# A change to a kernel

A Trainium2 kernel in raw Bass. Each change is traced through the code before it is run; then its result is given, and at the end why.

## The inputs

From the reference program:

~~~python
kernel_name = 'mk_decoder_postln_d2_seqx_r8_93bd35'
~~~

The reference program's inputs, by name, type and shape:

~~~text
x: float32 [32, 100, 256]
ctx_2048: float32 [32, 1444, 256]
mask_BxS2_bk0: bool [32, 1444]
L0_attn_ln_g: float32 [256]
L0_attn_ln_b: float32 [256]
L0_attn_Wq: float32 [256, 256]
L0_attn_bq: float32 [256]
L0_attn_Wk: float32 [256, 256]
L0_attn_bk: float32 [256]
L0_attn_Wv: float32 [256, 256]
L0_attn_bv: float32 [256]
L0_attn_Wo: float32 [256, 256]
L0_attn_bo: float32 [256]
L0_ffn_Wg: float32 [8, 256, 256]
L0_ffn_Wu: float32 [8, 256, 256]
L0_ffn_Wd: float32 [8, 256, 256]
L0_ffn_Wr: float32 [256, 8]
L0_ffn_temperature: float32 [1]
L1_attn_wq: float32 [256, 256]
L1_attn_bq: float32 [256]
L1_attn_wk: float32 [256, 256]
L1_attn_bk: float32 [256]
L1_attn_wv: float32 [256, 256]
L1_attn_bv: float32 [256]
L1_attn_wp: float32 [256, 256]
L1_attn_bp: float32 [256]
L1_ffn_w_gate: int8 [256, 1024]
L1_ffn_w_up: int8 [256, 1024]
L1_ffn_w_down: int8 [1024, 256]
L1_ffn_s_gate: float32 [1024]
L1_ffn_s_up: float32 [1024]
L1_ffn_s_down: float32 [256]
~~~

## The kernel

This version passes the check below. Parts that the changes do not touch are left out, as marked.

~~~python
import concourse.bass as bass
from concourse import mybir
from contextlib import ExitStack
F32 = mybir.dt.float32
BF16 = mybir.dt.bfloat16
U8 = mybir.dt.uint8
I8 = mybir.dt.int8
ALU = mybir.AluOpType
ACT = mybir.ActivationFunctionType
AX = mybir.AxisListType
BATCH, SEQ, DIM, HEADS = 32, 100, 256, 16
HD = DIM // HEADS
KD = DIM // 128
HPB = 128 // HD
CTX = 1444
# ... lines 16 to 19 left out
BANK = 512
# ... lines 21 to 25 left out
    def sbuf(self, name, shape, dt=F32):
        return self.stack.enter_context(self.nc.sbuf_tensor(f"{self.prefix}_{name}", shape, dt))
    def psum(self, name, shape, dt=F32):
        return self.stack.enter_context(self.nc.psum_tensor(f"{self.prefix}_{name}", shape, dt))
    def sem(self, name):
        sem = self.nc.alloc_semaphore(f"{self.prefix}_{name}")
        self.sems.append(sem)
        return sem
# ... lines 34 to 37 left out
def after(engine, sem, count):
    if not isinstance(count, int) or count > 0:
        engine.wait_ge(sem, count)
class Chain:
    def __init__(self, engine, sem):
        self.engine, self.sem, self.origin, self.n = engine, sem, 0, 0
# ... lines 44 to 49 left out
def self_attention_pass(nc, prefix, x_tokens, x_dram, ident, minus_half, wq, bq, wk, bk, wv, bv, wo, bo, ln_g, ln_b):
    pre_norm = ln_g is not None
    with ExitStack() as stack:
        mem = Memory(nc, stack, prefix)
# ... lines 54 to 85 left out
        score_ps = mem.psum("score_ps", [128, 4, BANK])
# ... lines 87 to 102 left out
        attended, mixed_ready = mem.sem("attended"), mem.sem("mixed_ready")
        mixed_turned, mixed_t_ready = mem.sem("mixed_turned"), mem.sem("mixed_t_ready")
        projected, x_bias_ready = mem.sem("projected"), mem.sem("x_bias_ready")
        summed_done, var_ready, rstd_ready, x_new = (mem.sem("summed_done"), mem.sem("var_ready"),
                                                     mem.sem("rstd_ready"), mem.sem("x_new"))
# ... lines 108 to 111 left out
        with nc.Block() as block:
# ... lines 113 to 130 left out
            def _(pool):
# ... lines 132 to 151 left out
                def residual_bias(i):
                    after(pool, summed_done, i)
# ... lines 154 to 159 left out
                def values(i):
                    pool.wait_ge(v_copied, i + 1)
                    after(pool, attended, i)
# ... lines 163 to 165 left out
                def step(i, back=True, ahead=True):
                    if back:
                        residual_bias(i - 2)
                    if ahead:
                        norm_power(i + 1)
                    if back:
                        final_power(i - 2)
                    values(i)
                norm_power(0)
                step(0, back=False)
                step(1, back=False)
                with pool.Fori(2, BATCH - 1) as i:
# ... lines 178 to 183 left out
            def _(act):
# ... lines 185 to 196 left out
                def turned_copy(i, t):
                    act.wait_ge(turned, TURNS * i + t + 1)
                    if t == 0:
                        after(act, attended, i)
# ... lines 201 to 207 left out
                def step(i):
                    queries(i)
                    values_copy(i)
                    turned_copy(i - 1, 0)
                    turned_copy(i - 1, 1)
                    exponentials(i)
# ... lines 214 to 217 left out
                with act.Fori(2, BATCH) as i:
# ... lines 219 to 222 left out
            def _(pe):
# ... lines 224 to 231 left out
                def project(i):
                    pe.wait_ge(xt_ready, i + 1)
                    after(pe, turned_copied, TURNS * (i - 1) if not isinstance(i, int) or i >= 1 else 0)
# ... lines 235 to 246 left out
                def scores(i):
# ... lines 248 to 250 left out
                    for b in range(4):
                        k, half = b // 2, b % 2
                        nc.tensor.matmul(score_ps[0:SEQ, b, 0:4 * SEQ], q_t[:, k, :],
                                         k_heads[:, k, 4 * half:4 * half + 4, :], start=True, stop=False)
                        last = nc.tensor.matmul(score_ps[0:SEQ, b, 0:4 * SEQ], ident_bf[0:SEQ, 0:SEQ], causal[:, :],
                                                start=False, stop=True)
                    last.then_inc(scores_done, 1)
                def turn_probs(i, t):
                    if t == 0:
                        pe.wait_ge(probs_ready, i + 1)
                        pe.wait_ge(v_copied, BATCH if isinstance(i, int) and i == BATCH - 1 else i + 2)
                    else:
                        pe.wait_ge(turned_copied, TURNS * i + t)
                    for h in range(HT):
                        last = nc.tensor.transpose(turn_ps[0:SEQ, h // 4, (h % 4) * SEQ:(h % 4 + 1) * SEQ],
                                                   probs[:, HT * t + h, :], ident[0:SEQ, 0:SEQ])
                    last.then_inc(turned, 1)
                def attend(i):
                    pe.wait_ge(turned_copied, TURNS * (i + 1))
                    pe.wait_ge(v_ready, i + 1)
                    after(pe, summed_done, i)
                    for h in range(HEADS):
                        last = nc.tensor.matmul(out_ps[0:SEQ, (HD + 1) * h:(HD + 1) * (h + 1)], probs_t[:, h, :],
                                                v_ones[:, h, :], start=True, stop=True)
                    last.then_inc(attended, 1)
# ... lines 276 to 287 left out
                def step(i, back=True, ahead=True):
                    project(i)
                    if back:
                        turn_mixed(i - 2)
                    scores(i)
                    if back:
                        project_out(i - 2)
                    turn_probs(i - 1, 0)
                    if ahead:
                        turn_x(i + 1)
                    turn_probs(i - 1, 1)
                    attend(i - 1)
# ... lines 300 to 303 left out
                step(1, back=False)
                with pe.Fori(2, BATCH - 1) as i:
# ... lines 306 to 309 left out
                turn_probs(BATCH - 1, 0)
                turn_probs(BATCH - 1, 1)
                attend(BATCH - 1)
# ... lines 313 to 315 left out
            def _(dve):
# ... lines 317 to 344 left out
                def keys(i):
# ... lines 346 to 355 left out
                def shift_scores(i):
                    dve.wait_ge(scores_done, i + 1)
                    view = score_ps[0:SEQ, :, 0:4 * SEQ].rearrange("q b (h k) -> q b h k", h=4)
# ... lines 359 to 364 left out
                def normalize(i):
                    dve.wait_ge(attended, i + 1)
# ... lines 367 to 377 left out
                def residual_norm(i):
                    dve.wait_ge(projected, i + 1)
                    dve.wait_ge(x_bias_ready, i + 1)
                    nc.vector.tensor_tensor(out=summed[:, :], in0=out_ps[0:SEQ, 0:DIM], in1=x_bias[:, :],
                                            op=ALU.add).then_inc(summed_done, 1)
                    dve.wait_ge(summed_done, i + 1)
                    nc.vector.bn_stats(stats[:, :], summed[:, :])
                    dve.drain()
                    chain(nc.vector.bn_aggr(mean_var[:, :], stats[:, :]))
                    nc.vector.tensor_scalar_add(var_eps[:, :], mean_var[:, 1:2], LN_EPS).then_inc(var_ready, 1)
                    dve.wait_ge(rstd_ready, i + 1)
                    nc.vector.tensor_scalar(x_tokens[:, i, :], summed[:, :], mean_var[:, 0:1], rstd[:, 0:1],
                                            ALU.subtract, ALU.mult).then_inc(x_new, 1)
                def links_before(i):
                    first = isinstance(i, int) and i == 1
                    return NORM_LINKS * (i + 1) + i + (i - 1) + (0 if first else i - 2)
                def step(i, back=True, ahead=True):
                    chain.begin(links_before(i))
                    keys(i)
                    if back:
                        mixed_copy(i - 2)
                    if ahead:
                        norm_before(i + 1)
                    shift_scores(i)
                    if back:
                        residual_norm(i - 2)
                    if ahead:
                        x_turned(i + 1)
                    normalize(i - 1)
                    assert chain.n == 2 + (1 if back else 0) + (NORM_LINKS if ahead else 0)
# ... lines 408 to 410 left out
                keys(0)
# ... lines 412 to 414 left out
                step(1, back=False)
                with dve.Fori(2, BATCH - 1) as i:
# ... lines 417 to 420 left out
                residual_norm(BATCH - 2)
                normalize(BATCH - 1)
                mixed_copy(BATCH - 1)
                residual_norm(BATCH - 1)
                dve.wait_ge(x_new, BATCH)
def load_pass(nc, prefix, x_tokens, source):
    with ExitStack() as stack:
        mem = Memory(nc, stack, prefix)
# ... lines 429 to 437 left out
        mem = Memory(nc, stack, prefix)
# ... lines 439 to 447 left out
        mem = Memory(nc, stack, "const")
# ... lines 449 to 458 left out
def experts_pass(nc, x_tokens, ident, minus_half, wg, wu, wd, wr, temperature):
# ... lines 460 to 466 left out
    with ExitStack() as stack:
        mem = Memory(nc, stack, "moe")
# ... lines 469 to 502 left out
        var_ready, rstd_ready, x_new = mem.sem("var_ready"), mem.sem("rstd_ready"), mem.sem("x_new")
        temp_ready, rows_ready = mem.sem("temp_ready"), mem.sem("rows_ready")
        WEIGHTS = 16 * 5
        with nc.Block() as block:
# ... lines 507 to 515 left out
            def _(pool):
# ... lines 517 to 521 left out
                with pool.Fori(0, GROUPS) as g:
# ... lines 523 to 527 left out
            def _(act):
# ... lines 529 to 538 left out
                def step(g):
                    act.wait_ge(logits_done, g + 1)
                    nc.scalar.activation(tanh_z[:, :, :],
                                         xt_ps[0:SEQ, 0, TOK:TOK + GROUP * EXPERTS].rearrange("s (r e) -> s r e", r=GROUP),
                                         ACT.Tanh, scale=half_inv_temp[:, 0:1]).then_inc(router_tanh, 1)
                    gate_tanh(g, 0)
                    act.wait_ge(distance_ready, g + 1)
                    nc.scalar.activation(narrow[:, :, :], dist[:, :, :], ACT.Exp, scale=-1.0 / 0.1)
                    nc.scalar.activation(wide[:, :, :], dist[:, :, :], ACT.Exp, scale=-1.0 / 0.3).then_inc(router_exp, 1)
                    for u in range(1, UNITS):
                        gate_tanh(g, u)
                step(0)
                with act.Fori(1, GROUPS) as g:
                    step(g)
            @block.tensor
            def _(pe):
# ... lines 555 to 600 left out
                with pe.Fori(1, GROUPS) as g:
                    step(g)
            @block.vector
            def _(dve):
# ... lines 605 to 676 left out
                def layer_norm(g):
# ... lines 678 to 689 left out
                    last.then_inc(x_new, 1)
                def step(g):
                    chain.begin(1 + g * LINKS)
                    gather_rows(g)
                    dve.wait_ge(xt_done, g + 1)
                    after(dve, gate_up_done, UNITS * g)
                    nc.vector.tensor_copy(x_t[:, :, :], xt_ps[:, :, 0:TOK]).then_inc(xt_ready, 1)
                    distances(g)
                    hidden(g, 0)
                    route(g)
                    hidden(g, 1)
                    for e in range(1, EXPERTS):
                        for f in range(FT):
                            hidden(g, FT * e + f)
                        add_expert(g, e - 1)
                    add_expert(g, EXPERTS - 1)
                    layer_norm(g)
                    assert chain.n == LINKS
                step(0)
                with dve.Fori(1, GROUPS) as g:
                    step(g)
                dve.wait_ge(x_new, GROUPS)
def quantized_ffn_pass(nc, x_tokens, ident, minus_half, w_gate, w_up, w_down, s_gate, s_up, s_down):
# ... lines 713 to 715 left out
    with ExitStack() as stack:
        mem = Memory(nc, stack, "qffn")
        packed = mem.sbuf("packed", [128, KD, INTER // 4], mybir.dt.int32)
        packed_up = mem.sbuf("packed_up", [128, KD, INTER // 4], mybir.dt.int32)
        packed_down = mem.sbuf("packed_down", [128, FT, DIM // 4], mybir.dt.int32)
# ... lines 721 to 747 left out
        var_ready, rstd_ready, x_new = mem.sem("var_ready"), mem.sem("rstd_ready"), mem.sem("x_new")
        WEIGHTS = 16 * 6
        with nc.Block() as block:
# ... lines 751 to 761 left out
            def _(pool):
                with pool.Fori(0, GROUPS) as g:
# ... lines 764 to 768 left out
            def _(act):
# ... lines 770 to 780 left out
                def step(g):
                    for u in range(FT):
                        gate_tanh(g, u)
                step(0)
                with act.Fori(1, GROUPS) as g:
                    step(g)
            @block.tensor
            def _(pe):
# ... lines 789 to 819 left out
                with pe.Fori(1, GROUPS) as g:
                    step(g)
            @block.vector
            def _(dve):
# ... lines 824 to 842 left out
                def step(g):
# ... lines 844 to 870 left out
                    last.then_inc(x_new, 1)
                    assert chain.n == LINKS
                step(0)
                with dve.Fori(1, GROUPS) as g:
                    step(g)
                dve.wait_ge(x_new, GROUPS)
TILES = 12
TILE = 120
LAST = CTX - (TILES - 1) * TILE
FOUR = 4
CHUNKS = TILES // FOUR
def tile_rows(t):
    return LAST if t == TILES - 1 else TILE
def chunk_columns(c):
    return c * FOUR * TILE, sum(tile_rows(t) for t in range(FOUR * c, FOUR * c + FOUR))
def load_context(engine, destination, ctx_row, arrived):
    body = (TILES - 1) * TILE
    engine.dma_start(destination[0:TILE, 0:TILES - 1, :],
                     ctx_row[0:body].rearrange("(p t) d -> p t d", t=TILES - 1)).then_inc(arrived, 16)
    engine.dma_start(destination[0:LAST, TILES - 1, :], ctx_row[body:CTX]).then_inc(arrived, 16)
# ... lines 891 to 905 stand in the diff
        part_max = mem.sbuf("part_max", [SEQ, 2])
        row_max = mem.sbuf("row_max", [SEQ, 1])
        neg_max = mem.sbuf("neg_max", [SEQ, 1])
        any_key = mem.sbuf("any_key", [SEQ, 1])
        part_sum = mem.sbuf("part_sum", [SEQ, 2])
        inv_sum = mem.sbuf("inv_sum", [SEQ, 1])
        factor = mem.sbuf("factor", [SEQ, 1])
        summed = mem.sbuf("summed", [SEQ, DIM])
        stats = mem.sbuf("stats", [SEQ, 6])
        mean_var = mem.sbuf("mean_var", [SEQ, 2])
        var_eps = mem.sbuf("var_eps", [SEQ, 1])
        rstd = mem.sbuf("rstd", [SEQ, 1])
        turn_ps = mem.psum("turn_ps", [128, 2, BANK])
# ... lines 919 to 926 stand in the diff
        copied_dve, copied_act = mem.sem("copied_dve"), mem.sem("copied_act")
        scores_done, max_ready, probs_ready = mem.sem("scores_done"), mem.sem("max_ready"), mem.sem("probs_ready")
        probs_turned, probs_copied, attended = mem.sem("probs_turned"), mem.sem("probs_copied"), mem.sem("attended")
        summed_done, var_ready, rstd_ready, x_new = (mem.sem("summed_done"), mem.sem("var_ready"),
                                                     mem.sem("rstd_ready"), mem.sem("x_new"))
        DVE_TURNS, ACT_TURNS = (TURNS + 1) // 2, TURNS // 2
        def turn_bank(p, u):
            return turn_ps[:, (TURNS * p + u) % 2, :]
        def previous_copied(engine, b, u):
            back = u - 2
            row = b if back >= 0 else b - 1
            back %= TURNS
            if back % 2 == 0:
# ... lines 940 to 976 stand in the diff
                    act.wait_ge(turned, TURNS * b + u + 1)
                    if u == 1:
# ... lines 979 to 985 stand in the diff
                    after(act, probs_turned, CHUNKS * b)
                    body = 2 * FOUR * TILE
                    nc.scalar.activation(probs[:, 0:body].rearrange("q (c k) -> q c k", c=2),
                                         score_ps[0:SEQ, 0:2, 0:FOUR * TILE], ACT.Exp, bias=neg_max[:, 0:1],
                                         scale=SCALE, accum_out=part_sum[:, 0:1])
                    nc.scalar.activation(probs[:, body:CTX], score_ps[0:SEQ, 2, 0:CTX - body], ACT.Exp,
                                         bias=neg_max[:, 0:1], scale=SCALE,
                                         accum_out=part_sum[:, 1:2]).then_inc(probs_ready, 1)
                def probs_copy(b, p, c):
                    act.wait_ge(probs_turned, CHUNKS * b + c + 1)
                    if c == 0:
                        after(act, attended, b)
                    bank = probs_ps[:, (CHUNKS * p + c) % 2, :]
                    full = FOUR if c < CHUNKS - 1 else FOUR - 1
                    last = nc.scalar.activation(probs_t[0:TILE, FOUR * c:FOUR * c + full, :],
                                                bank[0:TILE, 0:full * SEQ].rearrange("k (t q) -> k t q", t=full), ACT.Copy)
                    if full < FOUR:
                        last = nc.scalar.activation(probs_t[0:LAST, TILES - 1, :], bank[0:LAST, full * SEQ:FOUR * SEQ],
                                                    ACT.Copy)
                    last.then_inc(probs_copied, 1)
                def step(b, p):
# ... lines 1007 to 1023 stand in the diff
                def turn(b, p, j, u):
                    if u == 0:
                        pe.wait_ge(x_row_ready, b + 1)
                    if u == 1:
                        pe.wait_ge(keys_in[p], 32 * (j + 1))
                    previous_copied(pe, b, u)
                    bank = turn_bank(p, u)
                    if u == 0:
                        for k in range(KD):
                            last = nc.tensor.transpose(bank[:, k * SEQ:(k + 1) * SEQ],
                                                       x_row[p][:, k * 128:(k + 1) * 128], ident[0:SEQ, 0:SEQ])
                    else:
                        k, c = (u - 1) // CHUNKS, (u - 1) % CHUNKS
                        for n in range(FOUR):
                            t = FOUR * c + n
                            rows = tile_rows(t)
                            last = nc.tensor.transpose(bank[:, n * TILE:n * TILE + rows],
                                                       keys[p][0:rows, t, k * 128:(k + 1) * 128], ident[0:rows, 0:rows])
                    last.then_inc(turned, 1)
                def scores(b, p):
                    pe.wait_ge(mask_ready, b + 1)
                    pe.wait_ge(copied_dve, DVE_TURNS * (b + 1))
                    pe.wait_ge(copied_act, ACT_TURNS * (b + 1))
# ... lines 1047 to 1057 stand in the diff
                        pe.wait_ge(probs_ready, b + 1)
                    after(pe, probs_copied, CHUNKS * b + c - 1 if not isinstance(b, int) or CHUNKS * b + c >= 1 else 0)
                    bank = probs_ps[:, (CHUNKS * p + c) % 2, :]
                    for n in range(FOUR):
                        t = FOUR * c + n
                        rows = tile_rows(t)
                        last = nc.tensor.transpose(bank[0:rows, n * SEQ:(n + 1) * SEQ],
                                                   probs[:, t * TILE:t * TILE + rows], ident[0:SEQ, 0:SEQ])
                    last.then_inc(probs_turned, 1)
                def attend(b, p):
                    pe.wait_ge(probs_copied, CHUNKS * (b + 1))
                    after(pe, summed_done, b)
                    for t in range(TILES):
                        rows = tile_rows(t)
                        last = nc.tensor.matmul(out_ps[0:SEQ, 0:DIM], probs_t[0:rows, t, :], keys[p][0:rows, t, :],
                                                start=(t == 0), stop=(t == TILES - 1))
                    last.then_inc(attended, 1)
                def step(b, p, j):
# ... lines 1076 to 1094 stand in the diff
                FRONT_LINKS, BACK_LINKS = 2, 4
                def turn_copy(b, p, u):
                    dve.wait_ge(turned, TURNS * b + u + 1)
                    if u <= 2:
                        after(dve, scores_done, b)
                    bank = turn_bank(p, u)
                    if u == 0:
                        last = nc.vector.tensor_copy(x_t[:, :, :], bank[:, 0:KD * SEQ].rearrange("p (k s) -> p k s", k=KD))
# ... lines 1103 to 1109 stand in the diff
                    after(dve, scores_done, b - 1 if not isinstance(b, int) or b >= 1 else 0)
# ... lines 1111 to 1119 stand in the diff
                    after(dve, probs_ready, b)
                    nc.vector.tensor_reduce(part_max[:, 0:1], score_ps[0:SEQ, 0:2, 0:FOUR * TILE], AX.XY, ALU.max)
                    chain(nc.vector.tensor_reduce(part_max[:, 1:2], score_ps[0:SEQ, 2, 0:CTX - 2 * FOUR * TILE], AX.X, ALU.max))
                    chain(nc.vector.tensor_tensor(out=row_max[:, :], in0=part_max[:, 0:1], in1=part_max[:, 1:2], op=ALU.max))
                    nc.vector.tensor_scalar(neg_max[:, :], row_max[:, :], -SCALE, None, ALU.mult).then_inc(max_ready, 1)
                def sums(b):
                    dve.wait_ge(probs_ready, b + 1)
                    nc.vector.tensor_scalar(any_key[:, :], row_max[:, :], HIDDEN / 2, None, ALU.is_gt)
                    chain(nc.vector.tensor_tensor(out=inv_sum[:, :], in0=part_sum[:, 0:1], in1=part_sum[:, 1:2], op=ALU.add))
                    chain(nc.vector.reciprocal(inv_sum[:, :], inv_sum[:, :]))
                    chain(nc.vector.tensor_tensor(out=factor[:, :], in0=inv_sum[:, :], in1=any_key[:, :], op=ALU.mult))
                def residual_norm(b, p):
                    dve.wait_ge(attended, b + 1)
                    nc.vector.scalar_tensor_tensor(out=summed[:, :], in0=out_ps[0:SEQ, 0:DIM], scalar=factor[:, 0:1],
                                                   in1=x_row[p][:, :], op0=ALU.mult, op1=ALU.add).then_inc(summed_done, 1)
                    dve.wait_ge(summed_done, b + 1)
                    nc.vector.bn_stats(stats[:, :], summed[:, :])
# ... lines 1137 to 1167 stand in the diff
    PARTS_K = (0, 1, 2, 0, 1, 0)
    STACK = len(PARTS_Q) * HD
    ROWS = STACK + 3
    SCALE = float(HD) ** -0.5
    HIDDEN_SCORE = -10000.0
    REACH = CTX - SEQ - (TILES - 1) * TILE
    FOUR_Q = FOUR * SEQ
    VALUE = HD + 1
    KEY_UNITS = KD * CHUNKS
    HH = HEADS // 2
    MAX_CHUNK = 482
    HIDES_AT = (TILES - 1) * TILE - (CHUNKS - 1) * MAX_CHUNK
    NEG_ROW = STACK
    FULL = 128
    KEY_COLUMNS = (TILES - 1) * TILE + FULL
# ... lines 1183 to 1188 left out
    def unit_plan(b):
        kept = UNITS
        if isinstance(b, int) and b < 2:
            kept = [x for x in kept if x[0] != "out" and (b > 0 or x != ("neg", 3, 1))]
        if isinstance(b, int) and b == LAST_ROW:
            kept = [x for x in kept if x[0] in ("out", "hidden", "neg") or x == ("query", 4, 1)]
        return [(kind, s, n, at) for at, (kind, s, n) in enumerate(kept)]
    def units_of(b):
        return len(unit_plan(b))
    parts_dram = nc.dram_tensor("key_parts", (2, KD, 3, 128, CTX), BF16, kind="Internal").ap()
    with ExitStack() as stack:
        mem = Memory(nc, stack, "cross")
        keys = [mem.sbuf(f"keys{p}", [LAST, TILES, DIM]) for p in range(2)]
        values = [mem.sbuf(f"values{p}", [LAST, TILES, VALUE_COLUMNS]) for p in range(2)]
        parts = mem.sbuf("parts", [128, 3, KD, CTX], BF16)
        rest = mem.sbuf("rest", [128, 2, FOUR * TILE + LAST - TILE])
# ... lines 1205 to 1217 left out
        probs = mem.sbuf("probs", [LAST, 2, CHUNKS, FOUR_Q])
# ... lines 1219 to 1229 left out
        hides = mem.sbuf("hides", [LAST, SEQ])
        hides_bf = mem.sbuf("hides_bf", [LAST, SEQ], BF16)
# ... lines 1232 to 1239 left out
        keys_in = [mem.sem(f"keys_in{p}") for p in range(2)]
# ... lines 1241 to 1258 left out
        def number(x):
            return isinstance(x, int)
        def rows_before(n, back):
            return max(n - back, 0) if number(n) else n - back
# ... lines 1263 to 1272 left out
        with nc.Block() as block:
            @block.sync
            def _(sp):
                def load_keys(n, p):
# ... lines 1277 to 1279 left out
                    load_context(sp, keys[p], ctx[n], keys_in[p])
# ... lines 1281 to 1289 left out
                def stack_keys(n, p, j, k):
# ... lines 1291 to 1296 left out
                    for block_row, part in enumerate(PARTS_K):
                        sp.dma_start(key_op[p][HD * block_row:HD * (block_row + 1), HH * k:HH * (k + 1), 0:CTX],
# ... lines 1299 to 1302 left out
                def step(b, p, j):
                    prepare = not number(b) or b < LAST_ROW
                    if not number(b) or b >= 2:
                        store(b - 2)
                    if not number(b) or b >= 1:
                        load_residual(b - 1)
                    if prepare:
                        load_queries(b + 1)
                    if not number(b) or b + 2 <= LAST_ROW:
                        load_keys(b + 2, p)
                    if prepare:
                        write_parts(b + 1, 1 - p, 0)
                        write_parts(b + 1, 1 - p, 1)
                        stack_keys(b + 1, 1 - p, j + p, 0)
                    if prepare:
                        stack_keys(b + 1, 1 - p, j + p, 1)
# ... lines 1319 to 1326 left out
                with sp.Fori(1, BATCH // 2 - 1) as j:
# ... lines 1328 to 1336 left out
            def _(pool):
# ... lines 1338 to 1350 left out
                for p in range(2):
                    chain(nc.gpsimd.memset(values[p][:, :, :], 1.0))
                    chain(nc.gpsimd.memset(key_op[p][STACK:ROWS, :, 0:CTX], 1.0))
                    chain(nc.gpsimd.memset(key_op[p][:, :, CTX:KEY_COLUMNS], 1.0))
# ... lines 1355 to 1362 left out
                def copy_values(b, p, j):
                    pool.wait_ge(keys_in[p], 32 * (j + 1))
                    after(pool, applied, HEADS * rows_before(b, 1))
                    plain(head_values(p)[0:TILE, 0:TILES - 1, :, 0:HD],
                          keys[p][0:TILE, 0:TILES - 1, :].rearrange("k t (h e) -> k t h e", h=HEADS))
                    plain(head_values(p)[:, TILES - 1, :, 0:HD],
                          keys[p][:, TILES - 1, :].rearrange("k (h e) -> k h e", h=HEADS)).then_inc(values_ready, 1)
                def low_parts(n, u, before):
                    k, c = u // CHUNKS, u % CHUNKS
                    at, width = chunk_columns(c)
                    pool.wait_ge(turn_free, before + 1)
                    chain(plain(parts[:, 1, k, at:at + width], rest[:, u % 2, 0:width]))
                    nc.gpsimd.tensor_tensor(out=parts[:, 2, k, at:at + width], in0=rest[:, u % 2, 0:width],
                                            in1=parts[:, 1, k, at:at + width], op=ALU.subtract).then_inc(low_ready, 1)
# ... lines 1377 to 1392 left out
                def step(b, p, j):
                    copy_values(b, p, j)
                    if not number(b) or b >= 2:
                        power(b - 2)
                    for kind, s, n, at in unit_plan(b):
                        if kind == "key":
                            low_parts(b + 1, n, first_unit(b) + at)
                        if kind == "key" and n == 1:
                            split_queries(b + 1)
# ... lines 1402 to 1413 left out
                with pool.Fori(1, BATCH // 2 - 1) as j:
# ... lines 1415 to 1421 left out
            def _(act):
                act.wait_ge(consts_ready, CONSTS)
                def hi_part(n, p, j, u):
                    k, c = u // CHUNKS, u % CHUNKS
                    at, width = chunk_columns(c)
# ... lines 1427 to 1429 left out
                    nc.scalar.activation(parts[:, 0, k, at:at + width], turn_ps[:, 0:width], ACT.Copy).then_inc(hi_ready, 1)
# ... lines 1431 to 1437 left out
                def neg_copy(r, p, half):
                    act.wait_ge(neg_turned, 2 * r + half + 1)
                    at = slice(HH * half, HH * (half + 1))
                    nc.scalar.activation(query_op[p][NEG_ROW:ROWS, at, :],
# ... lines 1442 to 1453 left out
                def exponentials(r, h):
# ... lines 1455 to 1459 left out
                    nc.scalar.activation(probs[:, h % 2, :, :], prob_ps[0:LAST, :, 0:FOUR_Q], ACT.Exp,
# ... lines 1461 to 1465 left out
                def step(b, p, j):
                    plan = {s: (kind, n) for kind, s, n, _ in unit_plan(b)}
                    if not number(b) or b >= 2:
                        copy_out(b - 2)
                    for s in range(HEADS):
                        if not number(b) or b >= 1:
                            exponentials(b - 1, s)
                        kind, n = plan.get(s, (None, 0))
                        if kind == "key":
                            hi_part(b + 1, 1 - p, j + p, n)
                        if kind == "hidden":
                            hidden_values(b, p)
                        if kind == "query":
                            query_copy(b if n == 1 else b + 1, p if n == 1 else 1 - p, n)
                        if kind == "neg":
                            neg_copy(b - n, 1 - p if n == 1 else p, n)
                        if s == 4 and (not number(b) or b >= 1):
                            hidden_probability(b - 1, 1 - p)
# ... lines 1484 to 1488 left out
                with act.Fori(1, BATCH // 2 - 1) as j:
# ... lines 1490 to 1501 left out
            def _(pe):
                pe.wait_ge(consts_ready, CONSTS)
                def turn_keys(n, p, j, u, before):
                    k, c = u // CHUNKS, u % CHUNKS
                    if u == 0:
                        pe.wait_ge(keys_in[p], 32 * (j + 1))
                    after(pe, turn_free, before)
                    for i in range(FOUR):
                        t = FOUR * c + i
                        rows = tile_rows(t)
                        last = nc.tensor.transpose(turn_ps[:, i * TILE:i * TILE + rows],
                                                   keys[p][0:rows, t, k * 128:(k + 1) * 128], ident[0:rows, 0:rows])
                    last.then_inc(key_turned, 1)
                def turn_queries(n, half, before):
                    pe.wait_ge(q_parts_ready, n + 1)
                    pe.wait_ge(turn_free, before)
                    bank = turn_ps[:, :].bitcast(BF16)
                    for i in range(HH):
                        last = nc.tensor.transpose(bank[0:STACK, i * SEQ:(i + 1) * SEQ],
# ... lines 1521 to 1523 left out
                def sum_hidden(b, p, before):
                    pe.wait_ge(values_ready, b + 1)
                    pe.wait_ge(turn_free, before)
                    nc.tensor.matmul(turn_ps[0:SEQ, 0:HEADS * VALUE], hides[:, :],
                                     values[p][:, TILES - 1, 0:HEADS * VALUE],
                                     start=True, stop=True).then_inc(hidden_turned, 1)
                def turn_neg(r, half, before):
                    pe.wait_ge(neg_parts_ready, 2 * r + half + 1)
                    pe.wait_ge(turn_free, before)
                    bank = turn_ps[:, :].bitcast(BF16)
                    for i in range(HH):
                        last = nc.tensor.transpose(bank[NEG_ROW:ROWS, i * SEQ:(i + 1) * SEQ],
                                                   neg_parts[:, HH * half + i, :], ident_bf[0:SEQ, 0:SEQ])
                    last.then_inc(neg_turned, 1)
                def head_scores(p, h):
                    for t in range(TILES):
                        target = prob_ps[0:FULL, t // FOUR, (t % FOUR) * SEQ:(t % FOUR + 1) * SEQ]
                        if t == TILES - 1:
                            nc.tensor.matmul(target, ident_bf[0:LAST, 0:FULL], hides_bf[:, :], start=True, stop=False)
                        last = nc.tensor.matmul(target, key_op[p][:, h, t * TILE:t * TILE + FULL],
                                                query_op[p][:, h, :], start=(t < TILES - 1), stop=True)
# ... lines 1545 to 1576 left out
                def apply(r, p, h):
# ... lines 1578 to 1581 left out
                    for t in range(TILES):
                        rows = tile_rows(t)
                        last = nc.tensor.matmul(out_ps[OUT_ROWS * i:OUT_ROWS * (i + 1), SEQ * g:SEQ * (g + 1)],
                                                values[p][0:rows, t, VALUE * h:VALUE * h + OUT_ROWS],
                                                probs[0:rows, h % 2, t // FOUR, (t % FOUR) * SEQ:(t % FOUR + 1) * SEQ],
                                                start=(t == 0), stop=(t == TILES - 1))
                    last.then_inc(applied, 1)
                def step(b, p, j):
                    plan = {s: (kind, n, at) for kind, s, n, at in unit_plan(b)}
                    going = not number(b) or b >= 1
                    for s in range(HEADS):
# ... lines 1593 to 1595 left out
                        kind, n, at = plan.get(s, (None, 0, 0))
                        before = first_unit(b) + at
# ... lines 1598 to 1616 left out
                with pe.Fori(1, BATCH // 2 - 1) as j:
# ... lines 1618 to 1633 left out
            def _(dve):
                chain = Chain(dve, dve_chain_sem)
                dve.wait_ge(consts_ready, CONSTS)
                def key_rest(n, u, before):
                    width = chunk_columns(u % CHUNKS)[1]
# ... lines 1639 to 1644 left out
                    at = chunk_columns(c)[0]
                    nc.vector.tensor_tensor(out=rest[:, u % 2, 0:width], in0=turn_ps[:, 0:width],
                                            in1=parts[:, 0, k, at:at + width], op=ALU.subtract).then_inc(turn_free, 1)
# ... lines 1648 to 1654 left out
                def negate(r, half):
# ... lines 1656 to 1658 left out
                    at = slice(HH * half, HH * (half + 1))
                    chain(nc.vector.tensor_tensor(out=row_max[:, at], in0=part_max[:, at, 0], in1=part_max[:, at, 1],
                                                  op=ALU.max))
                    chain(nc.vector.tensor_scalar(neg_max[:, at], row_max[:, at], floor[:, 0:1], -1.0, ALU.max, ALU.mult))
                    chain(nc.vector.tensor_copy(neg_parts[:, at, 0], neg_max[:, at]))
                    chain(nc.vector.tensor_tensor(out=neg_rest[:, at], in0=neg_max[:, at], in1=neg_parts[:, at, 0],
                                                  op=ALU.subtract))
                    chain(nc.vector.tensor_copy(neg_parts[:, at, 1], neg_rest[:, at]))
                    nc.vector.tensor_tensor(out=neg_parts[:, at, 2], in0=neg_rest[:, at], in1=neg_parts[:, at, 1],
# ... lines 1668 to 1692 left out
                def scale_rows(r):
                    dve.wait_ge(rstd_ready, r + 1)
                    after(dve, x_out, 16 * r)
                    nc.vector.tensor_scalar(result[:, :], attn[:, :], mean_var[:, 0:1], rstd[:, 0:1],
                                            ALU.subtract, ALU.mult).then_inc(finished, 1)
# ... lines 1698 to 1701 left out
                def step(b, p, j):
                    chain.begin(links_before(b))
                    plan = {s: (kind, n, at) for kind, s, n, at in unit_plan(b)}
                    for s in range(HEADS):
                        head_max(b, s)
                        if s == 2 and (not number(b) or b >= 1):
                            negate(b - 1, 1)
                            hidden_power(b - 1)
                        if s == 3 and (not number(b) or b >= 2):
                            scale_rows(b - 2)
                        if s == 11:
                            negate(b, 0)
                        kind, n, at = plan.get(s, (None, 0, 0))
                        if kind == "key":
                            key_rest(b + 1, n, first_unit(b) + at)
                        if kind == "out":
                            finish(b - 2, p, first_unit(b) + at)
# ... lines 1719 to 1722 left out
                with dve.Fori(1, BATCH // 2 - 1) as j:
# ... lines 1724 to 1732 left out
                scale_rows(LAST_ROW - 1)
                finish(LAST_ROW, 1, units + 2)
                scale_rows(LAST_ROW)
# ... lines 1736 to 1739 left out
        mem = Memory(nc, outer, "shared")
# ... lines 1741 to 1762 left out
def kernel(**inputs):
# ... lines 1764 to 1768 left out
    for name,a in inputs.items():
        a=np.ascontiguousarray(a)
        if a.dtype.itemsize==1: a=a.view(np.int32)
# ... lines 1772 to 1777 left out
~~~

## The check

Each version is built for the chip and then run in the instruction-level simulator with its race detector on. The run must end, and the outputs must be finite and agree with the reference within bounds. A version can fail by a data race, a semaphore race, a deadlock, NaN or inf, wrong values, a read of memory that it has not written, or a refusal by the build. The simulator fills memory that was never written with NaN and refuses most reads of bytes that still belong to an earlier tile.

## Change 1, to the kernel above

~~~diff
--- before.py
+++ after.py
@@ -891,15 +891,16 @@
 def memory_attention_pass(nc, x_tokens, ctx, mask_words, ident, minus_half):
     SCALE = float(DIM) ** -0.5
     HIDDEN = NEG / SCALE
+    AHEAD = 4
     TURNS = 1 + KD * CHUNKS
     with ExitStack() as stack:
         mem = Memory(nc, stack, "memory")
-        keys = [mem.sbuf(f"keys{p}", [LAST, TILES, DIM]) for p in range(2)]
+        keys = [mem.sbuf(f"keys{p}", [LAST, TILES, DIM]) for p in range(AHEAD)]
         keys_t = [mem.sbuf(f"keys_t{p}", [128, KD, CTX]) for p in range(2)]
-        mask_row = [mem.sbuf(f"mask_row{p}", [1, CTX // 4], mybir.dt.int32) for p in range(2)]
+        mask_row = [mem.sbuf(f"mask_row{p}", [1, CTX // 4], mybir.dt.int32) for p in range(AHEAD)]
         mask_bias = [mem.sbuf(f"mask_bias{p}", [1, CTX], BF16) for p in range(2)]
         ones_row = mem.sbuf("ones_row", [1, SEQ], BF16)
-        x_row = [mem.sbuf(f"x_row{p}", [SEQ, DIM]) for p in range(2)]
+        x_row = [mem.sbuf(f"x_row{p}", [SEQ, DIM]) for p in range(AHEAD)]
         x_t = mem.sbuf("x_t", [128, KD, SEQ])
         probs = mem.sbuf("probs", [SEQ, CTX])
         probs_t = mem.sbuf("probs_t", [LAST, TILES, SEQ])
@@ -919,8 +920,8 @@
         score_ps = mem.psum("score_ps", [128, CHUNKS, BANK])
         probs_ps = mem.psum("probs_ps", [128, 2, BANK])
         out_ps = mem.psum("out_ps", [128, BANK])
-        keys_in = [mem.sem(f"keys_in{p}") for p in range(2)]
-        mask_in = [mem.sem(f"mask_in{p}") for p in range(2)]
+        keys_in = [mem.sem(f"keys_in{p}") for p in range(AHEAD)]
+        mask_in = [mem.sem(f"mask_in{p}") for p in range(AHEAD)]
         ones_ready, dve_chain_sem, pool_chain_sem = mem.sem("ones_ready"), mem.sem("dve_order"), mem.sem("pool_order")
         x_row_ready, mask_ready = mem.sem("x_row_ready"), mem.sem("mask_ready")
         turned = mem.sem("turned")
@@ -940,37 +941,40 @@
                 after(engine, copied_dve, DVE_TURNS * row + back // 2 + 1 if not isinstance(row, int) or row >= 0 else 0)
             else:
                 after(engine, copied_act, ACT_TURNS * row + back // 2 + 1 if not isinstance(row, int) or row >= 0 else 0)
+        def reused(b):
+            return b - AHEAD + 1 if not isinstance(b, int) or b >= AHEAD else 0
         with nc.Block() as block:
             @block.sync
             def _(sp):
                 def load(b, p):
-                    after(sp, attended, b - 1 if not isinstance(b, int) or b >= 1 else 0)
+                    after(sp, attended, reused(b))
                     load_context(sp, keys[p], ctx[b], keys_in[p])
-                    after(sp, mask_ready, b - 1 if not isinstance(b, int) or b >= 1 else 0)
+                    after(sp, mask_ready, reused(b))
                     sp.dma_start(mask_row[p][:, :], mask_words[bass.ds(b, 1), :]).then_inc(mask_in[p], 16)
-                load(0, 0)
-                load(1, 1)
-                with sp.Fori(1, BATCH // 2) as j:
-                    load(2 * j, 0)
-                    load(2 * j + 1, 1)
+                for p in range(AHEAD):
+                    load(p, p)
+                with sp.Fori(1, BATCH // AHEAD) as j:
+                    for p in range(AHEAD):
+                        load(AHEAD * j + p, p)
             @block.gpsimd
             def _(pool):
                 nc.gpsimd.memset(ones_row[:, :], 1.0).then_inc(ones_ready, 1)
                 def front(b, p):
-                    after(pool, summed_done, b - 1 if not isinstance(b, int) or b >= 1 else 0)
+                    after(pool, summed_done, reused(b))
                     nc.gpsimd.tensor_copy(x_row[p][:, :], x_tokens[:, b, :]).then_inc(x_row_ready, 1)
                 def back(b):
                     pool.wait_ge(var_ready, b + 1)
                     nc.gpsimd.tensor_tensor(out=rstd[:, :], in0=var_eps[:, :], in1=minus_half[0:SEQ, :],
                                             op=ALU.pow).then_inc(rstd_ready, 1)
-                front(0, 0)
-                front(1, 1)
+                for p in range(AHEAD):
+                    front(p, p)
                 back(0)
-                with pool.Fori(1, BATCH // 2) as j:
-                    for p in range(2):
-                        front(2 * j + p, p)
-                        back(2 * j + p - 1)
-                back(BATCH - 1)
+                with pool.Fori(1, BATCH // AHEAD) as j:
+                    for p in range(AHEAD):
+                        front(AHEAD * j + p, p)
+                        back(AHEAD * (j - 1) + p + 1)
+                for b in range(BATCH - AHEAD + 1, BATCH):
+                    back(b)
             @block.scalar
             def _(act):
                 def key_copy(b, p, u):
@@ -979,7 +983,7 @@
                         after(act, scores_done, b - 1 if not isinstance(b, int) or b >= 1 else 0)
                     k, c = (u - 1) // CHUNKS, (u - 1) % CHUNKS
                     at, width = chunk_columns(c)
-                    nc.scalar.activation(keys_t[p][:, k, at:at + width], turn_bank(p, u)[:, 0:width],
+                    nc.scalar.activation(keys_t[p % 2][:, k, at:at + width], turn_bank(p, u)[:, 0:width],
                                          ACT.Copy).then_inc(copied_act, 1)
                 def exponentials(b):
                     act.wait_ge(max_ready, b + 1)
@@ -1007,17 +1011,18 @@
                     for u in range(1, TURNS, 2):
                         key_copy(b, p, u)
                     for c in range(CHUNKS):
-                        probs_copy(b - 1, 1 - p, c)
+                        probs_copy(b - 1, (p - 1) % AHEAD, c)
                     exponentials(b)
                 for u in range(1, TURNS, 2):
                     key_copy(0, 0, u)
                 exponentials(0)
-                step(1, 1)
-                with act.Fori(1, BATCH // 2) as j:
-                    for p in range(2):
-                        step(2 * j + p, p)
+                for p in range(1, AHEAD):
+                    step(p, p)
+                with act.Fori(1, BATCH // AHEAD) as j:
+                    for p in range(AHEAD):
+                        step(AHEAD * j + p, p)
                 for c in range(CHUNKS):
-                    probs_copy(BATCH - 1, 1, c)
+                    probs_copy(BATCH - 1, AHEAD - 1, c)
             @block.tensor
             def _(pe):
                 pe.wait_ge(ones_ready, 1)
@@ -1047,11 +1052,11 @@
                     after(pe, probs_ready, b)
                     for c in range(CHUNKS):
                         at, width = chunk_columns(c)
-                        nc.tensor.matmul(score_ps[0:SEQ, c, 0:width], ones_row[:, :], mask_bias[p][:, at:at + width],
+                        nc.tensor.matmul(score_ps[0:SEQ, c, 0:width], ones_row[:, :], mask_bias[p % 2][:, at:at + width],
                                          start=True, stop=False)
                         for k in range(KD):
                             last = nc.tensor.matmul(score_ps[0:SEQ, c, 0:width], x_t[:, k, :],
-                                                    keys_t[p][:, k, at:at + width], start=False, stop=(k == KD - 1))
+                                                    keys_t[p % 2][:, k, at:at + width], start=False, stop=(k == KD - 1))
                     last.then_inc(scores_done, 1)
                 def turn_probs(b, p, c):
                     if c == 0:
@@ -1076,19 +1081,20 @@
                     for u in range(TURNS):
                         turn(b, p, j, u)
                     for c in range(CHUNKS):
-                        turn_probs(b - 1, 1 - p, c)
+                        turn_probs(b - 1, (p - 1) % AHEAD, c)
                     scores(b, p)
-                    attend(b - 1, 1 - p)
+                    attend(b - 1, (p - 1) % AHEAD)
                 for u in range(TURNS):
                     turn(0, 0, 0, u)
                 scores(0, 0)
-                step(1, 1, 0)
-                with pe.Fori(1, BATCH // 2) as j:
-                    for p in range(2):
-                        step(2 * j + p, p, j)
+                for p in range(1, AHEAD):
+                    step(p, p, 0)
+                with pe.Fori(1, BATCH // AHEAD) as j:
+                    for p in range(AHEAD):
+                        step(AHEAD * j + p, p, j)
                 for c in range(CHUNKS):
-                    turn_probs(BATCH - 1, 1, c)
-                attend(BATCH - 1, 1)
+                    turn_probs(BATCH - 1, AHEAD - 1, c)
+                attend(BATCH - 1, AHEAD - 1)
             @block.vector
             def _(dve):
                 chain = Chain(dve, dve_chain_sem)
@@ -1103,7 +1109,7 @@
                     else:
                         k, c = (u - 1) // CHUNKS, (u - 1) % CHUNKS
                         at, width = chunk_columns(c)
-                        last = nc.vector.tensor_copy(keys_t[p][:, k, at:at + width], bank[:, 0:width])
+                        last = nc.vector.tensor_copy(keys_t[p % 2][:, k, at:at + width], bank[:, 0:width])
                     last.then_inc(copied_dve, 1)
                 def hide(b, p, j):
                     dve.wait_ge(mask_in[p], 16 * (j + 1))
@@ -1111,9 +1117,9 @@
                     flags = mask_row[p][:, :].bitcast(U8)
                     body = (TILES - 1) * TILE
                     nc.vector.tensor_scalar(
-                        mask_bias[p][:, 0:body].rearrange("o (t p) -> o p t", p=TILE),
+                        mask_bias[p % 2][:, 0:body].rearrange("o (t p) -> o p t", p=TILE),
                         flags[:, 0:body].rearrange("o (p t) -> o p t", p=TILE), -HIDDEN, HIDDEN, ALU.mult, ALU.add)
-                    nc.vector.tensor_scalar(mask_bias[p][:, body:CTX], flags[:, body:CTX], -HIDDEN, HIDDEN,
+                    nc.vector.tensor_scalar(mask_bias[p % 2][:, body:CTX], flags[:, body:CTX], -HIDDEN, HIDDEN,
                                             ALU.mult, ALU.add).then_inc(mask_ready, 1)
                 def maximum(b):
                     dve.wait_ge(scores_done, b + 1)
@@ -1137,31 +1143,37 @@
                     dve.drain()
                     chain(nc.vector.bn_aggr(mean_var[:, :], stats[:, :]))
                     nc.vector.tensor_scalar_add(var_eps[:, :], mean_var[:, 1:2], LN_EPS).then_inc(var_ready, 1)
+                def scale_rows(b):
                     dve.wait_ge(rstd_ready, b + 1)
                     nc.vector.tensor_scalar(x_tokens[:, b, :], summed[:, :], mean_var[:, 0:1], rstd[:, 0:1],
                                             ALU.subtract, ALU.mult).then_inc(x_new, 1)
                 def step(b, p, j):
                     chain.begin(FRONT_LINKS + (b - 1) * (FRONT_LINKS + BACK_LINKS))
                     turn_copy(b, p, 0)
+                    if not isinstance(b, int) or b >= 2:
+                        scale_rows(b - 2)
                     sums(b - 1)
                     for u in range(2, TURNS, 2):
                         turn_copy(b, p, u)
                     hide(b, p, j)
                     maximum(b)
-                    residual_norm(b - 1, 1 - p)
+                    residual_norm(b - 1, (p - 1) % AHEAD)
                     assert chain.n == FRONT_LINKS + BACK_LINKS
                 chain.begin(0)
                 for u in range(0, TURNS, 2):
                     turn_copy(0, 0, u)
                 hide(0, 0, 0)
                 maximum(0)
-                step(1, 1, 0)
-                with dve.Fori(1, BATCH // 2) as j:
-                    for p in range(2):
-                        step(2 * j + p, p, j)
+                for p in range(1, AHEAD):
+                    step(p, p, 0)
+                with dve.Fori(1, BATCH // AHEAD) as j:
+                    for p in range(AHEAD):
+                        step(AHEAD * j + p, p, j)
                 chain.begin(FRONT_LINKS + (BATCH - 1) * (FRONT_LINKS + BACK_LINKS))
                 sums(BATCH - 1)
-                residual_norm(BATCH - 1, 1)
+                scale_rows(BATCH - 2)
+                residual_norm(BATCH - 1, AHEAD - 1)
+                scale_rows(BATCH - 1)
                 dve.wait_ge(x_new, BATCH)
 def cross_attention_pass(nc, x_in_dram, ctx, x_out_dram, ident):
     PARTS_Q = (0, 0, 0, 1, 1, 2)
~~~

### Trace

1. The hunks, in order.
- Setup: `AHEAD = 4`; `keys`, `mask_row`, `x_row` grow from two slots to four.
- Semaphores: `keys_in` and `mask_in` grow from two to four.
- `reused(b)` is added; SP `load`, Pool `front` and `back` use four slots and new loop trips.
- ACT: `keys_t[p % 2]`, row b-1's slot is `(p - 1) % AHEAD`, new loop trips.
- PE: `mask_bias[p % 2]`, `keys_t[p % 2]`, the same slot arithmetic and loops.
- DVE: the same slot arithmetic; the tail of `residual_norm` becomes `scale_rows(b)`, run as `scale_rows(b - 2)` in the next step.

2. Space. LAST = 1444 - 1320 = 124. One `keys` slot is 12*256*4 = 12288 bytes per partition, `mask_row` 1444, `x_row` 1024. The growth is 2*14756 = 29512 bytes. The visible pass is then 49152 (`keys`) + 23104 (`keys_t`) + 5776 + 5776 + 4096 + 800 + 5776 + 4800 + about 1.4 KB, near 101 KB. Row storage of 32*256*4 = 32768 for `x_tokens` gives about 134 KB, with a few constants. The Trainium skill's SBUF page gives about 208 KiB usable, so space is ample. PSUM stays at 2+3+2+1 = 8 banks. Four more semaphores join a pass with 22; the core has 256, of which some are reserved.

3. Slots of `keys`. Does a load overwrite a row still being read? `load(4, 0)` waits `attended` >= `reused(4)` = 1. The last reader of slot 0's row 0 is `attend(0, 0)`, which raises `attended` to 1; its transposes in `turn(0, ...)` precede it on PE, whose matmuls complete in program order per the TensorE page. In the loop, j = 4, p = 2: b = 18, the wait is 15, and row 14 is the old owner. Last: b = 31 waits 28, for row 27. Exact each time.

4. Arrival counts. Each `load_context` adds 16 + 16 to `keys_in[p]`. PE waits `keys_in[p], 32 * (j + 1)` and row 4j+p is load number j+1 of slot p: rows 1, 2, 3 use j = 0 and wait 32; row 4 waits 64; row 31 (j = 7, p = 3) waits 256. The two DMAs of one load share a semaphore, but the wait asks for the full sum, and the next load of that slot waits for `attended`, which follows it. `mask_in[p]` reaches 16*(j+1) in the same way. No mixed increments can meet these waits.

5. `mask_row`. `load(b)` waits `mask_ready` >= b - 3, raised by the second `tensor_scalar` of `hide(b - 4)`, the old owner of the slot. The first `tensor_scalar` precedes it in the strict FIFO of the Vector engine. Closed by `after(sp, mask_ready, reused(b))`.

6. Buffers kept at two slots. Could row b overwrite `keys_t[p % 2]` while `scores(b - 2)` reads it? ACT waits `scores_done` >= b - 1 at u == 1; DVE waits `scores_done` >= b at u <= 2. `hide` waits b - 1 for `mask_bias`. For row 4, slot 0's previous owner is row 2, whose `scores` makes `scores_done` 3 = b - 1. Parity of p equals parity of b because AHEAD is even, so writer and reader name the same slot.

7. PSUM bank parity. `turn_bank` is (7p+u) % 2 and `probs_ps` is (3p+c) % 2; both depend on p's parity only. Row b-1 uses `(p - 1) % AHEAD`: for p = 0 it is 3, odd, the former 1; for p = 2 it is 1. Writers and readers on PE, ACT and DVE pass the same p, and the waits in `previous_copied` count by b. Bank alternation is unchanged across the step from p = 3 to p = 0.

8. `x_row`. `front(b, p)` waits `summed_done` >= b - 3. The old owner b - 4 is last read by `residual_norm(b - 4)`, whose `scalar_tensor_tensor` raises it to b - 3. PE's transpose of that row came earlier, since `attended` depends on it. The four initial `front` calls fill four untouched slots, and PE waits `x_row_ready` >= b + 1 before reading.

9. Pool row coverage. `back(0)` precedes the loop. At j = 1: `back` 1, 2, 3, 4; at j = 4: 13 to 16; at j = 7: 25 to 28. The tail `range(29, 32)` gives 29, 30, 31. All 32 rows occur once and in order. `front` covers 0 to 3, then 4 to 31.

10. Does Pool's interleaving deadlock with the delayed scaling? `back(n)` follows `front(n + 3)`, which needs `summed_done` >= n, raised by `residual_norm(n - 1)` in DVE step n. `back(n)` needs `var_ready` >= n + 1, from DVE step n + 1. `scale_rows(n)` is in step n + 2, after both. For n = 1: `front(4)` needs `summed_done` 1 (step 1), `back(1)` needs `var_ready` 2 (step 2), and step 3 scales row 1. PE never waits on `rstd_ready` except through DVE's later steps. SP's `load(4)` needs only row 0 attended and hidden, while rows 1 to 3 are already loading. No cycle.

11. Delayed reads in DVE. `scale_rows(b - 2)` reads `summed`, `mean_var` and `rstd`, single buffers. Is any overwritten first? In step b it stands after `turn_copy(b, p, 0)` and before `residual_norm(b - 1)`, the next writer of `summed` and `mean_var`, with `sums`, `hide` and `maximum` between. Its inputs are settled: `summed` through `dve.wait_ge(summed_done, ...)`, `mean_var` through the `chain` on `bn_aggr`, both one step before.

12. Removed adjacency: `rstd_ready` used to be awaited directly after the `var_eps` write. Could the next `var_eps` write overtake Pool's read? `residual_norm(b - 1)` writes it after `scale_rows(b - 2)` has waited `rstd_ready` >= b - 1, so `back(b - 2)` has completed its read. For `rstd`, `back(b - 1)` starts only after `var_ready` >= b, raised behind `scale_rows(b - 2)` and several chain waits on DVE. Both hold.

13. Edges. Step 1 skips scaling; step 2 scales 0; step 31 scales 29 and normalizes 30. The epilogue does `sums(31)`, `scale_rows(30)`, `residual_norm(31, 3)`, `scale_rows(31)`. `x_new` reaches 32, matching `dve.wait_ge(x_new, BATCH)`. `scale_rows` adds no chain link, so 2 + 3 + 1 = 6 still meets the assert, and `chain.begin` counts are unaltered. Row b-2 of `x_tokens` is written after `front(b - 2)` read it, through `x_row_ready`, `turned` and DVE.

14. Other operands. The instructions keep their shapes, dtypes and engines; all `scale_rows` operands begin at partition 0 in SBUF. ACT and PE epilogues name row 31's slot as `AHEAD - 1` = 3, which is 31 % 4.

15. No fault was found. The riskiest new access is the late read of single-buffered `summed`, `mean_var` and `rstd`; it is closed by the placement of `scale_rows(b - 2)` ahead of `residual_norm(b - 1)`, whose `var_ready` alone releases the next `rstd` write. The forecast is a pass.

Verdict before the run: it passes the check (chance of passing: 92 in 100).

### Result

The version failed with a data race.

~~~text
RaceCondition: Single-core race (core 0)
WRITE(memory_summed) without proper synchronization with prior op READ(memory_summed) which is DVE instruction #1179, but this WRITE is only synchronized with DVE instructions through #1178.
Prior Instruction I-2388 : DVE TensorScalarPtr wait:S[memory_rstd_ready]>=31 out=[dt.float32@layer0_x_tokens_set+7680:[[8192, 100], [1, 256]]] in=[dt.float32@memory_summed_set:[[256, 100], [1, 256]], dt.float32@memory_mean_var_set:[[2, 100], [1, 1]], dt.float32@memory_rstd_set:[[1, 100], [1, 1]]] op0=AluOpType.subtract reverse0=False op1=AluOpType.mult reverse1=False apply_transpose=False is_tensor_scalar_addr=False is_scalar_tensor_tensor=False is_tensor_tensor_scan=False negate_second_output=False  update:S[memory_x_new]++1
Current Instruction I-2390 : DVE TensorScalarPtr wait:S[memory_attended]>=32 out=[dt.float32@memory_summed_set:[[256, 100], [1, 256]]] in=[dt.float32@memory_out_ps_set:[[512, 100], [1, 256]], dt.float32@memory_factor_set:[[1, 100], [1, 1]], dt.float32@memory_x_row3_set:[[256, 100], [1, 256]]] op0=AluOpType.mult reverse0=False op1=AluOpType.add reverse1=False apply_transpose=False is_tensor_scalar_addr=False is_scalar_tensor_tensor=True is_tensor_tensor_scan=False negate_second_output=False  update:S[memory_summed_done]++1
~~~

## Trying a fix

The prior instruction waits `rstd_ready` >= 31 and reads `summed`, so it is `scale_rows(30)`. The current one waits `attended` >= 32, reads `x_row3` and writes `summed`: it opens `residual_norm(31, 3)`. The wait for `attended` says nothing about that DVE read, and DVE is synchronized with itself only through #1178, one short of #1179. In `step`, the change puts `scale_rows(b - 2)` before `sums(b - 1)`, whose three chain links cover the read. Its new epilogue line `scale_rows(BATCH - 2)` stands after `sums(BATCH - 1)`, so those links come too early. A repair can put a DVE completion wait or an explicit drain between read and write. Moving the line ahead of `sums(BATCH - 1)` restores the order of `step` and reuses existing links. No other printed place has that order.

~~~diff
--- before.py
+++ after.py
@@ -1171,6 +1171,6 @@
                         step(AHEAD * j + p, p, j)
                 chain.begin(FRONT_LINKS + (BATCH - 1) * (FRONT_LINKS + BACK_LINKS))
+                scale_rows(BATCH - 2)
                 sums(BATCH - 1)
-                scale_rows(BATCH - 2)
                 residual_norm(BATCH - 1, AHEAD - 1)
                 scale_rows(BATCH - 1)
~~~

The three chained instructions of `sums(31)` now follow `scale_rows(30)`, and waiting on them likely covers its reads of `summed` and `mean_var`, as in every `step`; the body of `Chain` is left out. Counts do not move, since `scale_rows` adds no link. `back(30)` needs only `var_ready` 31 from step 31, so the earlier wait for `rstd_ready` 31 closes no cycle. The remaining risk is a fault that this race hid. Chance of passing: 94 in 100.

The patched version passed the check.

The run confirms that the new order leaves no race in the simulator; the patched version was not run on a chip. It cures the fault, giving up only the start of `sums(31)` before `rstd_ready` reaches 31. A wait for `x_new` >= 31, or a `dve.drain()` as after `bn_stats`, directly before `residual_norm(31, 3)` would be another repair. "As in every `step`" is false for step 1, which scales no row. That the waits of `Chain` cover the read is inferred, since its body is left out.

## Why change 1 failed

The deciding rule is the message's: between two DVE compute instructions, program order does not order a write behind an earlier read; a wait that covers that read's completion, such as one on a later DVE instruction's, or a drain is needed. Before the change the scaling ended `residual_norm(30)`, so the epilogue's `sums(31)` followed it and gave that cover. Whether a chip would be harmed is unclear: the Trainium skill's VectorE page measures same-engine read-after-write as unsafe, and a write after a read is a different case.

The trace in hindsight. Step 13 went wrong. It printed the order "`sums(31)`, `scale_rows(30)`, `residual_norm(31, 3)`" and checked coverage, counts and the `x_tokens` row, but no wait ahead of the write of `summed`. Step 11 had tested overwriting of `summed` only in `step`, "with `sums`, `hide` and `maximum` between"; in the epilogue `sums` comes first and nothing stands between. Step 15 then closed the risk by "the placement of `scale_rows(b - 2)` ahead of `residual_norm(b - 1)`", which takes issue order for a completed read.

The printed epilogue, the single `summed` buffer and the lone `dve.wait_ge(attended, b + 1)` showed it before the run: no wait on `x_new` or on a later DVE increment lies between read and write. The patched version puts the waits of `sums(31)` there. The slot counts in steps 3, 4 and 8 recount correctly.

To carry over. When an instruction is moved later in a software pipeline, redo the check for each single buffer it reads in the epilogue as well as the loop: find, ahead of the next write of that buffer, a wait that covers the read's completion, even on the same engine, where for two compute instructions an explicit drain between read and write serves too. A wait that merely stands between them, as the one for `attended` does here, is not enough.
